# A change to a kernel

A Trainium2 kernel in Tile for eight cores. Each change is traced through the code before it is run; then its result is given, and at the end why.

## The inputs

From the reference program:

~~~python
kernel_name = 'mk_decoder_postln_d1_seqx_r8_1b6bd1'
~~~

The reference program's inputs, by name, type and shape, before any split over the cores:

~~~text
x: bfloat16 [4, 256, 256]
ctx_2048: bfloat16 [4, 1601, 256]
L0_attn_q_wei: bfloat16 [256, 256]
L0_attn_k_wei: bfloat16 [256, 256]
L0_attn_v_wei: bfloat16 [256, 256]
L0_attn_out_wei: bfloat16 [256, 256]
L0_xattn_wq: bfloat16 [256, 256]
L0_xattn_bq: bfloat16 [256]
L0_xattn_wkv: bfloat16 [512, 256]
L0_xattn_bkv: bfloat16 [512]
L0_xattn_wp: bfloat16 [256, 256]
L0_xattn_bp: bfloat16 [256]
L0_ffn_W1: bfloat16 [8, 256, 512]
L0_ffn_b1: bfloat16 [8, 512]
L0_ffn_W2: bfloat16 [8, 512, 512]
L0_ffn_b2: bfloat16 [8, 512]
L0_ffn_W3: bfloat16 [8, 512, 256]
L0_ffn_b3: bfloat16 [8, 256]
L0_ffn_Wg: bfloat16 [256, 8]
L0_ffn_bg: bfloat16 [8]
~~~

## The kernel

This version passes the check below.

~~~python
import concourse.bass as bass
import concourse.tile as tile
from concourse import mybir
F32 = mybir.dt.float32
BF = mybir.dt.bfloat16
I8 = mybir.dt.int8
ACTF = mybir.ActivationFunctionType
OP = mybir.AluOpType
AX = mybir.AxisListType
NKT = 13
NKEY = 1601
NEG = -66504.0
EPS = 1e-5
def input_shard_spec():
    return {
        "x": (("core_a", "core_b"), None, None),
        "ctx_2048": (("core_a", "core_b"), None, None),
    }
def kernel(tc, ins, outs):
    nc = tc.nc
    with tc.sbuf_pool(name="const", bufs=1) as cp, tc.sbuf_pool(name="work", bufs=1) as wk, \
            tc.sbuf_pool(name="rot", bufs=6) as rot, tc.psum_pool(name="ps", bufs=1) as ps:
        _body(tc, nc, ins, outs[0], cp, wk, rot, ps)
def _body(tc, nc, ins, out, cp, wk, rot, pspool):
    ET = mybir.EngineType
    uid = [0]
    def P(name, bank, n=1, dt=F32):
        uid[0] += 1
        return pspool.tile([128, n * (512 if dt == F32 else 1024)], dt, name=f"{name}{uid[0]}", offset=bank * 2048)
    mm = nc.tensor.matmul
    V = nc.vector
    S = nc.scalar
    G = nc.gpsimd
    x = ins["x"]
    ctx = ins["ctx_2048"]
    LNEXP = "natural_log_exp_and_others"
    def W(name, shape, dt=BF):
        return wk.tile(shape, dt, name=name)
    def C(name, shape, dt=BF):
        return cp.tile(shape, dt, name=name)
    def wsrc(name):
        return ins[name].rearrange("(c p) n -> p c n", p=128)
    man = tc.manual_schedule(engines={ET.PE, ET.Activation, ET.DVE, ET.Pool, ET.SP})
    with man:
        x_all = C("x_all", [128, 2, 256])
        kw, qw, vw = (C(n, [128, 2, 256]) for n in ("kw", "qw", "vw"))
        wkv = C("wkv", [128, 4, 256])
        ctx_s = C("ctx_s", [128, NKT, 256])
        ow, wq, wp = (C(n, [128, 2, 256]) for n in ("ow", "wq", "wp"))
        nc.sync.dma_start(out=x_all[:], in_=x[0].rearrange("(t p) d -> p t d", p=128))
        S.dma_start(out=qw[:], in_=wsrc("L0_attn_q_wei"))
        nc.sync.dma_start(out=kw[:], in_=wsrc("L0_attn_k_wei"))
        S.dma_start(out=vw[:], in_=wsrc("L0_attn_v_wei"))
        S.preload_act_table_set(LNEXP)
        nc.sync.dma_start(out=wkv[:], in_=wsrc("L0_xattn_wkv"))
        def ctx_load(a, b):
            nc.sync.dma_start(out=ctx_s[:, a:b, :], in_=ctx[0, a * 128:b * 128, :].rearrange("(k p) d -> p k d", p=128))
        ctx_load(0, 4)
        nc.sync.dma_start(out=wq[:], in_=wsrc("L0_xattn_wq"))
        nc.sync.dma_start(out=ow[:], in_=wsrc("L0_attn_out_wei"))
        ctx_load(4, 8)
        ctx_load(8, 12)
        nc.sync.dma_start(out=ctx_s[0:65, 12, :], in_=ctx[0, 1536:1601, :])
        nc.sync.dma_start(out=wp[:], in_=wsrc("L0_xattn_wp"))
        ident = C("ident", [128, 128])
        junk = C("junk", [128, 128])
        hmc = C("hmc", [128, 4])
        hm4 = C("hm4", [128, 4, 128])
        tri = C("tri", [128, 128])
        selx = C("selx", [128, 2, 128])
        vS = W("vS", [128, 2, 16, 17])
        V2 = W("V2", [128, NKT, 16, 17])
        pT0 = W("pT0", [128, 2, 2, 4, 2, 64])
        pT1 = W("pT1", [128, 2, 2, 4, 2, 64])
        b1p = C("b1p", [128, 4, 128])
        b2r = C("b2r", [32, 128])
        b2T = C("b2T", [128, 4, 2, 4])
        b3p = C("b3p", [128, 256])
        ones = C("ones", [128, 128])
        combp = C("combp", [128, 128])
        ust = C("ust", [128, 128])
        e8 = C("e8", [128, 8, 64])
        eps_t = C("eps_t", [128, 1], F32)
        V.memset(junk[:], 0.0)
        V.memset(ident[:], 1.0)
        V.memset(hmc[:], 1.0)
        V.memset(tri[:], 0.0)
        V.memset(ust[:], 1.0)
        V.memset(eps_t[:], EPS)
        V.memset(vS[:, :, :, 16:17], 1.0)
        V.memset(selx[:], 0.0)
        V.memset(pT1[:, :, :, :, 0, :], 0.0)
        V.memset(V2[:, :, :, 16:17], 1.0)
        V.memset(ones[:], 1.0)
        tpid = nc.tensor.partition_id()
        thalf = nc.tensor.snap(tpid % 2)
        G.affine_select(out=ident[:], in_=ident[:], pattern=[[-1, 128]], compare_op=OP.is_equal, fill=0.0,
                        base=0, channel_multiplier=1)
        for b0 in (0, 64):
            G.affine_select(out=hmc[b0:b0 + 64], in_=hmc[b0:b0 + 64], pattern=[[-16, 4]], compare_op=OP.is_ge, fill=0.0,
                            base=0, channel_multiplier=1)
            G.affine_select(out=hmc[b0:b0 + 64], in_=hmc[b0:b0 + 64], pattern=[[16, 4]], compare_op=OP.is_ge, fill=0.0,
                            base=15, channel_multiplier=-1)
        V.tensor_copy(out=hm4[:], in_=hmc[:].unsqueeze(2).to_broadcast([128, 4, 128]))
        G.affine_select(out=tri[:], in_=tri[:], pattern=[[1, 128]], compare_op=OP.is_ge, fill=NEG,
                        base=0, channel_multiplier=-1)
        ppid = G.partition_id()
        phalf = G.snap(ppid % 2)
        mk = C("mk", [128, 64])
        G.tensor_copy(out=mk[:], in_=tri[:, bass.ds(phalf * 64, 64)])
        for t in range(2):
            G.tensor_copy(out=selx[:, t, t * 64:t * 64 + 64], in_=ident[:, bass.ds(phalf * 64, 64)])
        bq = C("bq", [128, 2])
        bv = C("bv", [128, 256])
        bp = C("bp", [128, 256])
        bg = C("bg", [128, 8])
        wg = C("wg", [128, 2, 8])
        G.dma_start(out=bq[:], in_=ins["L0_xattn_bq"].rearrange("(c p) -> p c", p=128))
        G.dma_start(out=bv[:], in_=ins["L0_xattn_bkv"][None, 256:512].to_broadcast([128, 256]))
        G.dma_start(out=bp[:], in_=ins["L0_xattn_bp"][None, :].to_broadcast([128, 256]))
        G.dma_start(out=bg[:], in_=ins["L0_ffn_bg"][None, :].to_broadcast([128, 8]))
        G.dma_start(out=wg[:], in_=ins["L0_ffn_Wg"].rearrange("(c p) n -> p c n", p=128))
        G.affine_select(out=ust[:], in_=ust[:], pattern=[[1, 128]], compare_op=OP.is_gt, fill=0.0,
                        base=0, channel_multiplier=-1)
        iota1 = C("iota1", [128, 64])
        G.iota(iota1[:], pattern=[[1, 64]], base=1, channel_multiplier=0, allow_small_or_imprecise_dtypes=True)
        G.memset(e8[:], 1.0)
        G.affine_select(out=e8[:], in_=e8[:], pattern=[[-1, 8], [0, 64]], compare_op=OP.is_equal, fill=0.0,
                        base=0, channel_multiplier=1)
        for t in (b1p, b3p, combp):
            G.memset(t[:], 0.0)
        for e2 in range(2):
            G.dma_start(out=b1p[e2 * 4:e2 * 4 + 4], in_=ins["L0_ffn_b1"].rearrange("(q e) (c p) -> e c q p", e=2, p=128)[e2])
        G.dma_start(out=b2r[:], in_=ins["L0_ffn_b2"].rearrange("e (c p) -> (e c) p", p=128))
        G.dma_start(out=b3p[0:8, :], in_=ins["L0_ffn_b3"][:, :])
        W1 = C("W1", [128, 8, 2, 512])
        W2 = C("W2", [128, 8, 4, 512])
        W3 = C("W3", [128, 8, 4, 256])
        for e in range(8):
            nc.sync.dma_start(out=W1[:, e], in_=ins["L0_ffn_W1"][e].rearrange("(c p) h -> p c h", p=128))
            nc.sync.dma_start(out=W2[:, e], in_=ins["L0_ffn_W2"][e].rearrange("(c p) h -> p c h", p=128))
            nc.sync.dma_start(out=W3[:, e], in_=ins["L0_ffn_W3"][e].rearrange("(c p) h -> p c h", p=128))
        def warm(n, bank):
            w = P("warm", bank)
            for _ in range(n):
                mm(w[:], lhsT=junk[:], rhs=junk[:].unsqueeze(1).to_broadcast([128, 4, 128]), start=True, stop=True)
        def tr2(src, bank):
            tp = P("tp", bank, dt=BF)
            for c in range(2):
                nc.tensor.transpose(tp[:, c * 128:(c + 1) * 128], src[:, c * 128:(c + 1) * 128], ident[:])
            return tp
        def ev2(tp, name):
            t = W(name, [128, 2, 128])
            V.tensor_copy(out=t[:], in_=tp[:, 0:256].rearrange("p (c t) -> p c t", c=2))
            return t
        def rstd(mv, name):
            lv = W(name + "_lv", [128, 1], F32)
            rs = W(name + "_rs", [128, 1], F32)
            S.activation(out=lv[:], in_=mv[:, 1:2], func=ACTF.Ln, bias=eps_t[:])
            S.activation(out=rs[:], in_=lv[:], func=ACTF.Exp, scale=-0.5)
            return rs
        def moments(src, name):
            st = W(name + "_st", [128, 6], F32)
            mv = W(name + "_mv", [128, 2], F32)
            V.bn_stats(out=st[:], in_=src)
            V.bn_aggr(out=mv[:], in_=st[:])
            return mv
        def ln_apply(src, dst, mv, rs):
            V.tensor_scalar(out=dst, in0=src, scalar1=mv[:, 0:1], scalar2=rs[:], op0=OP.subtract, op1=OP.mult)
        def qdq(src, dst, i8, name, n):
            am = W(name + "_am", [128, n], F32)
            sc = W(name + "_sc", [128, n], F32)
            iv = W(name + "_iv", [128, n], F32)
            yield V.tensor_reduce(out=am[:], in_=src, axis=AX.X, op=OP.max, apply_absolute_value=True)
            yield V.tensor_scalar(out=sc[:], in0=am[:], scalar1=1.0 / 127.0, scalar2=1e-8, op0=OP.mult, op1=OP.max)
            yield V.reciprocal(out=iv[:], in_=sc[:])
            for i in range(n):
                yield V.tensor_scalar(out=i8[:, i], in0=src[:, i], scalar1=iv[:, i:i + 1], scalar2=None, op0=OP.mult)
            for i in range(n):
                yield V.tensor_scalar(out=dst[:, i], in0=i8[:, i], scalar1=-127.0, scalar2=sc[:, i:i + 1], op0=OP.max, op1=OP.mult)
        def run(gen):
            for _ in gen:
                pass
        wkvT = W("wkvT", [128, 2, 512])
        ctxT = W("ctxT", [128, 2, 1664])
        K2 = W("K2", [128, 2, 1664])
        kts = [list(range(4 * j, min(4 * j + 4, NKT))) for j in range(4)]
        cols = [512, 512, 512, 65]
        def wkv_tr(bank):
            tp = P("wkvt", bank, dt=BF)
            for c in range(2):
                for o in range(4):
                    nc.tensor.transpose(tp[:, c * 512 + o * 128: c * 512 + (o + 1) * 128], wkv[:, o, c * 128:(c + 1) * 128], ident[:])
            return tp
        def ctx_tr(j, bank):
            tp = P("ctxt", bank, dt=BF)
            for i, kt in enumerate(kts[j]):
                w = 65 if kt == 12 else 128
                for c in range(2):
                    nc.tensor.transpose(tp[:, c * 512 + i * 128: c * 512 + i * 128 + w], ctx_s[0:w, kt, c * 128:(c + 1) * 128], ident[0:w, 0:w])
            return tp
        def ctx_ev(j, tp):
            n = cols[j]
            S.copy(out=ctxT[:, :, j * 512: j * 512 + n], in_=tp[:].rearrange("p (c t) -> p c t", c=2)[:, :, 0:n])
        def k_proj(j, bank):
            kp = P("kp", bank, 2)
            n = cols[j]
            for g in range(2):
                for c in range(2):
                    mm(kp[:, g * 512: g * 512 + n], lhsT=wkvT[:, c, g * 128:(g + 1) * 128], rhs=ctxT[:, c, j * 512: j * 512 + n],
                       start=(c == 0), stop=(c == 1))
            return kp
        def k_evac(j, kp):
            n = cols[j]
            S.copy(out=K2[:, :, j * 512: j * 512 + n], in_=kp[:].rearrange("p (g t) -> p g t", g=2)[:, :, 0:n])
        def k_proj1(j, g, bank):
            kp = P("kp", bank)
            n = cols[j]
            for c in range(2):
                mm(kp[:, 0:n], lhsT=wkvT[:, c, g * 128:(g + 1) * 128], rhs=ctxT[:, c, j * 512: j * 512 + n], start=(c == 0), stop=(c == 1))
            V.tensor_copy(out=K2[:, g, j * 512: j * 512 + n], in_=kp[:, 0:n])
        def k_proj3(bank):
            kp = P("kp", bank)
            n = cols[3]
            for g in range(2):
                for c in range(2):
                    mm(kp[:, g * 65:g * 65 + n], lhsT=wkvT[:, c, g * 128:(g + 1) * 128], rhs=ctxT[:, c, 1536:1536 + n], start=(c == 0), stop=(c == 1))
            V.tensor_copy(out=K2[:, :, 1536:1536 + n], in_=kp[:, 0:130].rearrange("p (g t) -> p g t", g=2))
        def v_proj(kt, bank):
            vp = P("vp", bank)
            n = 1 if kt == 12 else 2
            w = 65 if kt == 12 else 128
            for i in range(n):
                for c in range(2):
                    mm(vp[0:w, i * 256:(i + 1) * 256], lhsT=ctxT[:, c, (kt + i) * 128: (kt + i) * 128 + w], rhs=wkvT[:, c, 256:512],
                       start=(c == 0), stop=(c == 1))
            V.tensor_tensor(out=V2[0:w, kt:kt + n, :, 0:16], in0=vp[0:w, 0:256 * n].rearrange("p (t h d) -> p t h d", h=16, d=16),
                            in1=bv[0:w, :].rearrange("p (h d) -> p h d", h=16).unsqueeze(1).to_broadcast([w, n, 16, 16]), op=OP.add)
        warm(3, 0)
        xT = W("xT", [128, 2, 256])
        for c in range(2):
            xt_ps = P("xt", 6 + c, dt=BF)
            for t in range(2):
                nc.tensor.transpose(xt_ps[:, t * 128:(t + 1) * 128], x_all[:, t, c * 128:(c + 1) * 128], ident[:])
            V.tensor_copy(out=xT[:, c], in_=xt_ps[:, 0:256])
        warm(1, 0)
        q_ps = [P("q", 6), P("q", 7)]
        xTo = xT[:].rearrange("p c (b u) -> p c b u", b=2)[:, :, :, bass.ds(thalf * 64, 64)]
        qbd = W("qbd", [128, 2, 2, 4, 64])
        for g in range(2):
            for c in range(2):
                mm(q_ps[g][:, 0:128], lhsT=qw[:, c, g * 128:(g + 1) * 128], rhs=xTo[:, c], start=(c == 0), stop=(c == 1))
            V.tensor_tensor(out=qbd[:, g], in0=q_ps[g][:, 0:128].rearrange("p (b i) -> p b i", b=2).unsqueeze(2).to_broadcast([128, 2, 4, 64]),
                            in1=hm4[:, :, 0:64].unsqueeze(1).to_broadcast([128, 2, 4, 64]), op=OP.mult)
        kT = W("kT", [128, 2, 256])
        k_ps = [P("k", 4), P("k", 5)]
        for g in range(2):
            for c in range(2):
                mm(k_ps[g][:, 0:256], lhsT=kw[:, c, g * 128:(g + 1) * 128], rhs=xT[:, c, :], start=(c == 0), stop=(c == 1))
            S.copy(out=kT[:, g], in_=k_ps[g][:, 0:256])
        s_t = [P("s0", 0, 2), P("s1", 2, 2), P("s2", 4, 2)]
        def self_scores(s, kt, blk, first):
            for g in range(2):
                for h in range(2):
                    mm(s[:, h * 512 + g * 256: h * 512 + (g + 1) * 256], lhsT=kT[h * 64:(h + 1) * 64, g, kt * 128:(kt + 1) * 128],
                       rhs=qbd[h * 64:(h + 1) * 64, g, blk], start=(first and g == 0), stop=(g == 1), skip_group_check=True)
        def self_exp(s, pT, blk):
            S.activation(out=pT[:, :, :, :, blk, :].rearrange("p h g j i -> p (h g j) i"), in_=s[:].rearrange("p (a i) -> p a i", i=64),
                         func=ACTF.Exp, scale=0.25)
        def mask(s):
            for h in range(2):
                mm(s[:, h * 512:(h + 1) * 512], lhsT=ident[:], rhs=mk[:].unsqueeze(1).to_broadcast([128, 8, 64]), start=True, stop=False, skip_group_check=True)
        mask(s_t[1])
        self_scores(s_t[0], 0, 1, True)
        self_exp(s_t[0], pT0, 1)
        self_scores(s_t[1], 0, 0, False)
        self_exp(s_t[1], pT0, 0)
        mask(s_t[2])
        self_scores(s_t[2], 1, 1, False)
        self_exp(s_t[2], pT1, 1)
        v_ps = P("v", 6)
        for t in range(2):
            for c in range(2):
                mm(v_ps[:, t * 256:(t + 1) * 256], lhsT=xT[:, c, t * 128:(t + 1) * 128], rhs=vw[:, c, :], start=(c == 0), stop=(c == 1))
        wqd = W("wqd", [128, 2, 256])
        i8w = W("i8w", [128, 2, 256], I8)
        run(qdq(wq[:], wqd[:], i8w[:], "wq", 2))
        V.tensor_copy(out=vS[:, :, :, 0:16], in_=v_ps[:].rearrange("p (t h d) -> p t h d", t=2, h=16))
        tpk = wkv_tr(7)
        S.copy(out=wkvT[:], in_=tpk[:].rearrange("p (c o) -> p c o", c=2))
        tp0 = ctx_tr(0, 0)
        ctx_ev(0, tp0)
        o_ps = P("o", 6)
        o3 = o_ps[:, 0:272].rearrange("p (h d) -> p h d", d=17)
        for t, pT in enumerate((pT0, pT1)):
            for h in range(16):
                mm(o3[:, h, :], lhsT=pT[:, h // 4 % 2, h // 8, h % 4], rhs=vS[:, t, h, :], start=(t == 0 and h == 0), stop=(t == 1),
                   skip_group_check=True)
        tp1 = ctx_tr(1, 1)
        ctx_ev(1, tp1)
        rden = W("rden", [128, 2, 16], F32)
        o_s = W("o_s", [128, 256])
        V.reciprocal(out=rden[:, 0], in_=o3[:, :, 16])
        V.tensor_tensor(out=o_s[:].rearrange("p (h d) -> p h d", h=16), in0=o3[:, :, 0:16],
                        in1=rden[:, 0].unsqueeze(2).to_broadcast([128, 16, 16]), op=OP.mult)
        tp = tr2(o_s, 3)
        oT = ev2(tp, "oT")
        a_ps = P("a", 7)
        for t in range(2):
            mm(a_ps[:, 0:256], lhsT=selx[:, t, :], rhs=x_all[:, t, :], start=(t == 0), stop=False)
        tpw = P("wqt", 6, dt=BF)
        for c in range(2):
            for o in range(2):
                nc.tensor.transpose(tpw[:, c * 256 + o * 128: c * 256 + (o + 1) * 128], wqd[:, o, c * 128:(c + 1) * 128], ident[:])
        for c in range(2):
            mm(a_ps[:, 0:256], lhsT=oT[:, c, :], rhs=ow[:, c, :], start=False, stop=(c == 1))
        kp0 = k_proj(0, 4)
        kp1 = k_proj(1, 0)
        tp2 = ctx_tr(2, 2)
        tp3 = ctx_tr(3, 6)
        warm(2, 3)
        mv1 = moments(a_ps[:, 0:256], "l1")
        rs1 = rstd(mv1, "l1")
        wqT = W("wqT", [128, 2, 256])
        S.copy(out=wqT[:], in_=tpw[:, 0:512].rearrange("p (c o) -> p c o", c=2))
        k_evac(0, kp0)
        k_evac(1, kp1)
        mx, mn, nd, D, Dv, kq, r8, r127, sx = (W("q1" + n, [128, 1], F32) for n in ("mx", "mn", "nd", "D", "Dv", "kq", "r8", "r127", "sx"))
        V.tensor_reduce(out=mx[:], in_=a_ps[:, 0:256], axis=AX.X, op=OP.max)
        V.tensor_reduce(out=mn[:], in_=a_ps[:, 0:256], axis=AX.X, op=OP.min)
        V.tensor_scalar(out=nd[:], in0=mx[:], scalar1=-1.0, scalar2=mv1[:, 0:1], op0=OP.mult, op1=OP.add)
        V.tensor_scalar(out=r8[:], in0=rs1[:], scalar1=1e8, scalar2=None, op0=OP.mult)
        V.scalar_tensor_tensor(out=D[:], in0=mn[:], scalar=mv1[:, 0:1], in1=nd[:], op0=OP.subtract, op1=OP.min)
        V.tensor_scalar(out=r127[:], in0=rs1[:], scalar1=-1.0 / 127.0, scalar2=None, op0=OP.mult)
        V.reciprocal(out=Dv[:], in_=D[:])
        V.tensor_scalar(out=sx[:], in0=D[:], scalar1=r127[:], scalar2=1e-8, op0=OP.mult, op1=OP.max)
        V.tensor_scalar(out=kq[:], in0=Dv[:], scalar1=-127.0, scalar2=r8[:], op0=OP.mult, op1=OP.min)
        i8 = W("i8", [128, 256], I8)
        x1q = W("x1q", [128, 256])
        V.tensor_scalar(out=i8[:], in0=a_ps[:, 0:256], scalar1=mv1[:, 0:1], scalar2=kq[:], op0=OP.subtract, op1=OP.mult)
        V.tensor_scalar(out=x1q[:], in0=i8[:], scalar1=-127.0, scalar2=sx[:], op0=OP.max, op1=OP.mult)
        tp = tr2(x1q, 3)
        x1T = ev2(tp, "x1T")
        warm(1, 0)
        ctx_ev(2, tp2)
        ctx_ev(3, tp3)
        q2_ps = [P("q2", 4), P("q2", 5)]
        q2T = W("q2T", [128, 2, 128])
        q2bd = W("q2bd", [128, 2, 4, 128])
        for g in range(2):
            for c in range(2):
                mm(q2_ps[g][:, 0:128], lhsT=wqT[:, c, g * 128:(g + 1) * 128], rhs=x1T[:, c, :], start=(c == 0), stop=(c == 1))
        warm(2, 0)
        for g in range(2):
            V.scalar_tensor_tensor(out=q2bd[:, g], in0=q2_ps[g][:, 0:128].unsqueeze(1).to_broadcast([128, 4, 128]),
                                   scalar=bq[:, g:g + 1], in1=hm4[:], op0=OP.add, op1=OP.mult)
        x1 = W("x1", [128, 256], F32)
        ln_apply(a_ps[:, 0:256], x1[:], mv1, rs1)
        steps = [(kt, g) for kt in range(NKT) for g in range(2)]
        pend = {}
        o2_ps = P("o2", 6)
        o23 = o2_ps[:, 0:272].rearrange("p (h d) -> p h d", d=17)
        def score(i):
            kt, g = steps[i]
            w = 65 if kt == 12 else 128
            s = P("sx", (i % 3) * 2, 2)
            for h in range(2):
                mm(s[0:w, h * 512:(h + 1) * 512], lhsT=K2[h * 64:(h + 1) * 64, g, kt * 128: kt * 128 + w], rhs=q2bd[h * 64:(h + 1) * 64, g],
                   start=True, stop=True)
            p = rot.tile([128, 8, 128], BF, name="p_x")
            S.activation(out=p[0:w], in_=s[0:w].rearrange("p (h i) -> p h i", h=8), func=ACTF.Exp, scale=0.25)
            pend[i] = p
        def av(i):
            kt, g = steps[i]
            w = 65 if kt == 12 else 128
            p = pend.pop(i)
            for h in range(8):
                mm(o23[:, g * 8 + h, :], lhsT=p[0:w, h, :], rhs=V2[0:w, kt, g * 8 + h, :], start=(i == 0 and h == 0), stop=(kt == NKT - 1),
                   skip_group_check=True)
        x1b = W("x1b", [128, 256], F32)
        x1h = W("x1h", [128, 256])
        x1l = W("x1l", [128, 256])
        G.tensor_tensor(out=x1b[:], in0=x1[:], in1=bp[:], op=OP.add)
        G.tensor_copy(out=x1h[:], in_=x1b[:])
        G.tensor_tensor(out=x1l[:], in0=x1b[:], in1=x1h[:], op=OP.subtract)
        wpd = W("wpd", [128, 2, 256])
        wpT = W("wpT", [128, 2, 256])
        cs = W("cs", [128, 8], F32)
        n = len(steps)
        for p in range(NKT):
            score(2 * p)
            score(2 * p + 1)
            if p in (2, 4, 6, 8, 9, 10, 11, 12):
                warm(2 if p >= 10 else 1, 7)
            if p in (0, 1, 3, 5, 7, 8, 9):
                v_proj((0, 1, 3, 5, 7, 8, 9).index(p) * 2, 7)
            if p in (2, 4):
                k_proj1(2, (p - 2) // 2, 7)
            if p == 6:
                k_proj3(7)
            if p == 11:
                tpw = P("wpt", 7, dt=BF)
                for c in range(2):
                    for o in range(2):
                        nc.tensor.transpose(tpw[:, c * 256 + o * 128: c * 256 + (o + 1) * 128], wpd[:, o, c * 128:(c + 1) * 128], ident[:])
                V.tensor_copy(out=wpT[:], in_=tpw[:, 0:512].rearrange("p (c o) -> p c o", c=2))
            if p == 9:
                run(qdq(wp[:], wpd[:], i8w[:], "wp", 2))
            if p == 10:
                tpb = P("b2t", 7, dt=BF)
                nc.tensor.transpose(tpb[:, 0:32], b2r[:], ident[0:32, 0:32])
                V.tensor_copy(out=b2T[:].rearrange("p q e c -> p (q e c)"), in_=tpb[:, 0:32])
            if p == 12:
                cs_ps = P("cs", 7)
                for c in range(2):
                    mm(cs_ps[:, 0:8], lhsT=ones[:], rhs=wg[:, c, :], start=(c == 0), stop=(c == 1))
                V.tensor_copy(out=cs[:], in_=cs_ps[:, 0:8])
            if p >= 1:
                if p >= 2:
                    av(2 * p - 3)
                av(2 * p - 2)
        av(n - 3)
        a2_ps = P("a2", 4)
        a2t_ps = P("a2t", 5)
        for j, t in enumerate((x1h, x1l)):
            mm(a2_ps[:, 0:256], lhsT=ident[:], rhs=t[:], start=(j == 0), stop=False)
        for j, t in enumerate((x1h, x1l)):
            for g in range(2):
                mm(a2t_ps[:, g * 128:(g + 1) * 128], lhsT=t[:, g * 128:(g + 1) * 128], rhs=ident[:], start=(j == 0 and g == 0), stop=False,
                   skip_group_check=True)
        av(n - 2)
        av(n - 1)
        h1_ps = [None] * 4
        h2_ps = [None] * 4
        def bias1(q, bank):
            h1_ps[q] = P("h1p", bank)
            mm(h1_ps[q][:], lhsT=b1p[:, q, :], rhs=e8[:], start=True, stop=False, skip_group_check=True)
        def bias2(q, banks):
            h2_ps[q] = [P("h2p", bk) for bk in banks]
            k = 2 // len(banks)
            for i, t in enumerate(h2_ps[q]):
                V.tensor_copy(out=t[:, 0:k * 256].rearrange("p (a s) -> p a s", s=64),
                              in_=b2T[:, q, i * k:(i + 1) * k].rearrange("p e c -> p (e c)").unsqueeze(2).to_broadcast([128, k * 4, 64]))
        V.reciprocal(out=rden[:, 1], in_=o23[:, :, 16])
        o2 = W("o2s", [128, 256], F32)
        V.tensor_tensor(out=o2[:].rearrange("p (h d) -> p h d", h=16), in0=o23[:, :, 0:16],
                        in1=rden[:, 1].unsqueeze(2).to_broadcast([128, 16, 16]), op=OP.mult)
        o2q = W("o2q", [128, 256])
        run(qdq(o2[:].unsqueeze(1), o2q[:].unsqueeze(1), i8[:].unsqueeze(1), "o2", 1))
        for q in range(4):
            bias1(q, q)
        warm(1, 6)
        warm(3, 7)
        tp = tr2(o2q, 7)
        o2T = ev2(tp, "o2T")
        bias2(0, [6])
        for g in range(2):
            for c in range(2):
                mm(a2t_ps[:, g * 128:(g + 1) * 128], lhsT=wpT[:, c, g * 128:(g + 1) * 128], rhs=o2T[:, c, :], start=False, stop=(c == 1),
                   skip_group_check=True)
        for c in range(2):
            mm(a2_ps[:, 0:256], lhsT=o2T[:, c, :], rhs=wpT[:, c, :], start=False, stop=(c == 1))
        a2T = W("a2T", [128, 2, 128])
        S.copy(out=a2T[:], in_=a2t_ps[:, 0:256].rearrange("p (g t) -> p g t", g=2))
        mv2 = moments(a2_ps[:, 0:256], "l2")
        rs2 = rstd(mv2, "l2")
        g_ps = P("g", 7)
        for c in range(2):
            mm(g_ps[:, 0:8], lhsT=a2T[:, c, :], rhs=wg[:, c, :], start=(c == 0), stop=(c == 1))
        warm(3, 5)
        nmean, nmr, nm, gd = (W(n, [128, 1], F32) for n in ("nmean", "nmr", "nm", "gd"))
        u, lg, m8, ge, slot = (W(n, [128, 8], F32) for n in ("u", "lg", "m8", "ge", "slot"))
        msk = W("msk", [128, 8])
        x2b = W("x2b", [128, 256])
        V.tensor_scalar(out=nmean[:], in0=mv2[:, 0:1], scalar1=-1.0, scalar2=None, op0=OP.mult)
        V.scalar_tensor_tensor(out=u[:], in0=cs[:], scalar=nmean[:], in1=g_ps[:, 0:8], op0=OP.mult, op1=OP.add)
        V.scalar_tensor_tensor(out=lg[:], in0=u[:], scalar=rs2[:], in1=bg[:], op0=OP.mult, op1=OP.add)
        V.tensor_tensor(out=nmr[:], in0=nmean[:], in1=rs2[:], op=OP.mult)
        S.activation(out=x2b[:], in_=a2_ps[:, 0:256], func=ACTF.Identity, scale=rs2[:], bias=nmr[:])
        V.max(out=m8[:], in_=lg[:])
        V.tensor_scalar(out=msk[:], in0=lg[:], scalar1=m8[:, 1:2], scalar2=None, op0=OP.is_ge)
        V.tensor_scalar(out=nm[:], in0=m8[:, 0:1], scalar1=-1.0, scalar2=None, op0=OP.mult)
        S.activation(out=ge[:], in_=lg[:], func=ACTF.Exp, bias=nm[:], accum_out=gd[:])
        S.preload_act_table(ACTF.Gelu)
        pos_ps = P("pos", 7)
        mm(pos_ps[:, 0:8], lhsT=ust[:], rhs=msk[:], start=True, stop=True)
        warm(2, 5)
        V.scalar_tensor_tensor(out=slot[:], in0=pos_ps[:, 0:8], scalar=1.0, in1=msk[:], op0=OP.add, op1=OP.mult)
        sel = W("sel", [128, 8, 64])
        xgT = W("xgT", [128, 4, 2, 2, 64])
        def mksel(q):
            es = slice(q * 2, q * 2 + 2)
            V.tensor_tensor(out=sel[:, es], in0=iota1[:].unsqueeze(1).to_broadcast([128, 2, 64]),
                            in1=slot[:, es].unsqueeze(2).to_broadcast([128, 2, 64]), op=OP.is_equal)
        xg_ps = [None] * 4
        def gather(q, bank):
            xg_ps[q] = P("xg", bank)
            for c in range(2):
                mm(xg_ps[q][:, c * 128:(c + 1) * 128], lhsT=x2b[:, c * 128:(c + 1) * 128], rhs=sel[:, 2 * q:2 * q + 2, :],
                   start=(c == 0), stop=(c == 1), skip_group_check=True)
        def gevac(q, eng):
            f = S.copy if eng is S else V.tensor_copy
            f(out=xgT[:, q].rearrange("p c e s -> p (c e s)"), in_=xg_ps[q][:, 0:256])
        h1 = W("h1", [128, 4, 2, 4, 64])
        h2 = W("h2", [128, 4, 2, 4, 64])
        eo = W("eo", [128, 4, 256])
        selT = W("selT", [128, 4, 128])
        combT = W("combT", [128, 128])
        rgd = W("rgd", [128, 1], F32)
        comb = W("comb", [128, 8], F32)
        selw = W("selw", [128, 8, 64])
        def l1(q):
            ps = h1_ps[q]
            for e2 in range(2):
                for m in range(4):
                    o = e2 * 256 + m * 64
                    for c in range(2):
                        mm(ps[:, o:o + 64], lhsT=W1[:, 2 * q + e2, c, m * 128:(m + 1) * 128], rhs=xgT[:, q, c, e2, :], start=False, stop=(c == 1), skip_group_check=True)
            S.activation(out=h1[:, q], in_=ps[:].rearrange("p (e c s) -> p e c s", e=2, c=4), func=ACTF.Gelu)
        def l2(q):
            nb = len(h2_ps[q])
            for e2 in range(2):
                ps = h2_ps[q][e2 if nb == 2 else 0]
                for m in range(4):
                    o = m * 64 + (e2 * 256 if nb == 1 else 0)
                    for c in range(4):
                        mm(ps[:, o:o + 64], lhsT=W2[:, 2 * q + e2, c, m * 128:(m + 1) * 128], rhs=h1[:, q, e2, c, :], start=False, stop=(c == 3), skip_group_check=True)
                if nb == 2:
                    S.activation(out=h2[:, q, e2], in_=ps[:, 0:256].rearrange("p (c s) -> p c s", c=4), func=ACTF.Gelu)
            if nb == 1:
                S.activation(out=h2[:, q], in_=h2_ps[q][0][:].rearrange("p (e c s) -> p e c s", e=2, c=4), func=ACTF.Gelu)
        def l3(q, bank):
            ps = P("eop", bank)
            for c in range(4):
                for e2 in range(2):
                    mm(ps[e2 * 64:(e2 + 1) * 64, 0:256], lhsT=h2[:, q, e2, c, :], rhs=W3[:, 2 * q + e2, c, :], start=(c == 0), stop=(c == 3), skip_group_check=True)
            V.tensor_copy(out=eo[:, q, :], in_=ps[:, 0:256])
        mksel(0)
        gather(0, 5)
        mksel(1)
        gather(1, 7)
        gevac(0, V)
        mksel(2)
        l1(0)
        gather(2, 5)
        gevac(1, V)
        mksel(3)
        l1(1)
        gather(3, 7)
        gevac(2, V)
        gevac(3, V)
        l1(2)
        l1(3)
        bias2(1, [0])
        bias2(2, [1])
        V.reciprocal(out=rgd[:], in_=gd[:])
        V.scalar_tensor_tensor(out=comb[:], in0=ge[:], scalar=rgd[:], in1=msk[:], op0=OP.mult, op1=OP.mult)
        V.tensor_tensor(out=selw[:], in0=sel[:], in1=comb[:].unsqueeze(2).to_broadcast([128, 8, 64]), op=OP.mult)
        V.tensor_copy(out=combp[:, 0:8], in_=comb[:])
        y_ps = P("y", 5)
        ln_apply(a2_ps[:, 0:256], y_ps[:, 0:256], mv2, rs2)
        bias2(3, [2, 3])
        l2(0)
        l2(1)
        tp = P("selt", 7, dt=BF)
        for q in range(4):
            nc.tensor.transpose(tp[:, q * 128:(q + 1) * 128], selw[:, 2 * q:2 * q + 2, :], ident[:])
        nc.tensor.transpose(tp[:, 512:640], combp[:], ident[:])
        V.tensor_copy(out=selT[:], in_=tp[:, 0:512].rearrange("p (q t) -> p q t", q=4))
        V.tensor_copy(out=combT[:], in_=tp[:, 512:640])
        l2(2)
        l3(0, 4)
        l3(1, 6)
        l3(2, 0)
        l2(3)
        S.preload_act_table_set(LNEXP)
        mm(y_ps[:, 0:256], lhsT=combT[:], rhs=b3p[:], start=False, stop=False, skip_group_check=True)
        for q in range(3):
            mm(y_ps[:, 0:256], lhsT=selT[:, q, :], rhs=eo[:, q, :], start=False, stop=False, skip_group_check=True)
        l3(3, 7)
        mm(y_ps[:, 0:256], lhsT=selT[:, 3, :], rhs=eo[:, 3, :], start=False, stop=True, skip_group_check=True)
        mv3 = moments(y_ps[:, 0:256], "l3")
        rs3 = rstd(mv3, "l3")
        y = W("y", [128, 256])
        ln_apply(y_ps[:, 0:256], y[:], mv3, rs3)
    every = W("every", [128, 8, 256])
    with tc.collective(replica_groups=[list(range(8))], shared_outs=[every[:]], sems=1) as cc:
        (recv,) = cc.sems
        inc = cc.remote_dma_broadcast_einops(every[:], y[:], remote_sem=recv, repeat="R p f -> S p R f")
        cc.wait_inc(recv, inc, acquire=[every[:]])
    ev = every[:].rearrange("p (b h) d -> p b h d", h=2)
    for h in range(2):
        for blk, eng in enumerate((nc.sync, nc.scalar)):
            r = blk * 128 + h * 64
            eng.dma_start(out=out[:, r:r + 64, :].rearrange("b p d -> p b d"), in_=ev[blk * 64:(blk + 1) * 64, :, h, :])
~~~

## The check

Each version is built for the chip and then run in the instruction-level simulator with its race detector on. The run must end, and the outputs must be finite and agree with the reference within bounds. A version can fail by a data race, a semaphore race, a deadlock, NaN or inf, wrong values, a read of memory that it has not written, or a refusal by the build. The simulator fills memory that was never written with NaN and refuses most reads of bytes that still belong to an earlier tile. Tile gives a tile its slot at its first write; tiles of one tag take their slots in the order in which the code first writes them, while other ready work may be reordered; a deadlock over slots is found when the kernel is built.

## Change 1, to the kernel above

~~~diff
--- before.py
+++ after.py
@@ -4,12 +4,13 @@
 F32 = mybir.dt.float32
 BF = mybir.dt.bfloat16
 I8 = mybir.dt.int8
+I32 = mybir.dt.int32
 ACTF = mybir.ActivationFunctionType
 OP = mybir.AluOpType
 AX = mybir.AxisListType
 NKT = 13
 NKEY = 1601
-NEG = -66504.0
+NEG_A, NEG_B = 408.0, -163.0
 EPS = 1e-5
 def input_shard_spec():
     return {
@@ -102,10 +103,11 @@
             G.affine_select(out=hmc[b0:b0 + 64], in_=hmc[b0:b0 + 64], pattern=[[16, 4]], compare_op=OP.is_ge, fill=0.0,
                             base=15, channel_multiplier=-1)
         V.tensor_copy(out=hm4[:], in_=hmc[:].unsqueeze(2).to_broadcast([128, 4, 128]))
-        G.affine_select(out=tri[:], in_=tri[:], pattern=[[1, 128]], compare_op=OP.is_ge, fill=NEG,
+        G.affine_select(out=tri[:], in_=tri[:], pattern=[[1, 128]], compare_op=OP.is_ge, fill=NEG_B,
                         base=0, channel_multiplier=-1)
         ppid = G.partition_id()
         phalf = G.snap(ppid % 2)
+        id408 = C("id408", [128, 128])
         mk = C("mk", [128, 64])
         G.tensor_copy(out=mk[:], in_=tri[:, bass.ds(phalf * 64, 64)])
         for t in range(2):
@@ -237,6 +239,7 @@
             V.tensor_tensor(out=V2[0:w, kt:kt + n, :, 0:16], in0=vp[0:w, 0:256 * n].rearrange("p (t h d) -> p t h d", h=16, d=16),
                             in1=bv[0:w, :].rearrange("p (h d) -> p h d", h=16).unsqueeze(1).to_broadcast([w, n, 16, 16]), op=OP.add)
         warm(3, 0)
+        V.tensor_scalar(out=id408[:], in0=ident[:], scalar1=NEG_A, scalar2=None, op0=OP.mult)
         xT = W("xT", [128, 2, 256])
         for c in range(2):
             xt_ps = P("xt", 6 + c, dt=BF)
@@ -269,7 +272,7 @@
                          func=ACTF.Exp, scale=0.25)
         def mask(s):
             for h in range(2):
-                mm(s[:, h * 512:(h + 1) * 512], lhsT=ident[:], rhs=mk[:].unsqueeze(1).to_broadcast([128, 8, 64]), start=True, stop=False, skip_group_check=True)
+                mm(s[:, h * 512:(h + 1) * 512], lhsT=id408[:], rhs=mk[:].unsqueeze(1).to_broadcast([128, 8, 64]), start=True, stop=False, skip_group_check=True)
         mask(s_t[1])
         self_scores(s_t[0], 0, 1, True)
         self_exp(s_t[0], pT0, 1)
@@ -559,7 +562,14 @@
         V.tensor_copy(out=combp[:, 0:8], in_=comb[:])
         y_ps = P("y", 5)
         ln_apply(a2_ps[:, 0:256], y_ps[:, 0:256], mv2, rs2)
-        bias2(3, [2, 3])
+        bias2(3, [2, 5])
+        okf = W("okf", [128, 40])
+        bad_f = W("bad_f", [1, 1], F32)
+        bad_i = W("bad_i", [1, 1], I32)
+        rd = rden[:].rearrange("p a h -> p (a h)")
+        V.tensor_scalar(out=okf[:, 0:32], in0=rd, scalar1=1e-30, scalar2=None, op0=OP.is_ge)
+        V.scalar_tensor_tensor(out=okf[:, 0:32], in0=rd, scalar=1e25, in1=okf[:, 0:32], op0=OP.is_le, op1=OP.mult)
+        V.tensor_scalar(out=okf[:, 32:40], in0=slot[:], scalar1=64.0, scalar2=None, op0=OP.is_le)
         l2(0)
         l2(1)
         tp = P("selt", 7, dt=BF)
@@ -568,6 +578,10 @@
         nc.tensor.transpose(tp[:, 512:640], combp[:], ident[:])
         V.tensor_copy(out=selT[:], in_=tp[:, 0:512].rearrange("p (q t) -> p q t", q=4))
         V.tensor_copy(out=combT[:], in_=tp[:, 512:640])
+        ok_ps = P("ok", 3)
+        mm(ok_ps[0:1, 0:40], lhsT=ones[:, 0:1], rhs=okf[:], start=True, stop=True)
+        V.tensor_reduce(out=bad_f[:], in_=ok_ps[0:1, 0:40], axis=AX.X, op=OP.add)
+        V.tensor_scalar(out=bad_i[:], in0=bad_f[:], scalar1=-1.0, scalar2=5120.0, op0=OP.mult, op1=OP.add)
         l2(2)
         l3(0, 4)
         l3(1, 6)
@@ -583,6 +597,123 @@
         rs3 = rstd(mv3, "l3")
         y = W("y", [128, 256])
         ln_apply(y_ps[:, 0:256], y[:], mv3, rs3)
+    bad = nc.values_load(bad_i[0:1, 0:1], min_val=0, max_val=5120)
+    with tc.If(bad > 0, preferred_fallthrough_block=False):
+        def softmax_pv(s, nk, oh, vsl):
+            nt = (nk + 127) // 128
+            V.tensor_reduce(out=mx_[:], in_=s, axis=AX.X, op=OP.max)
+            V.tensor_scalar(out=mx_[:], in0=mx_[:], scalar1=-0.25, scalar2=None, op0=OP.mult)
+            S.activation(out=f_p[:, 0:nk], in_=s, func=ACTF.Exp, scale=0.25, bias=mx_[:], accum_out=den[:])
+            tp = P("f_t", 4, 2, dt=BF)
+            for t in range(nt):
+                w = min(128, nk - t * 128)
+                nc.tensor.transpose(tp[0:w, t * 128:(t + 1) * 128], f_p[:, t * 128:t * 128 + w], ident[:])
+                V.tensor_copy(out=f_pT[0:w, t, :], in_=tp[0:w, t * 128:(t + 1) * 128])
+            o = P("f_o", 6)
+            for t in range(nt):
+                w = min(128, nk - t * 128)
+                mm(o[:, 0:16], lhsT=f_pT[0:w, t, :], rhs=vsl(t, w), start=(t == 0), stop=(t == nt - 1))
+            V.reciprocal(out=den[:], in_=den[:])
+            V.tensor_scalar(out=oh, in0=o[:, 0:16], scalar1=den[:], scalar2=None, op0=OP.mult)
+        mx_ = W("f_mx", [128, 1], F32)
+        den = W("f_den", [128, 1], F32)
+        f_p = W("f_p", [128, NKEY])
+        f_pT = W("f_pT", [128, NKT, 128])
+        negt = W("negt", [128, 128])
+        V.memset(negt[:], NEG_B)
+        for h in range(16):
+            g, hf, j = h // 8, h // 4 % 2, h % 4
+            r = slice(hf * 64, hf * 64 + 64)
+            s = P("f_s", 0)
+            for b in range(2):
+                q = slice(b * 64, b * 64 + 64)
+                mm(s[q, 0:256], lhsT=qbd[r, g, b, j, :], rhs=kT[r, g, :], start=True, stop=False, skip_group_check=True)
+                mm(s[q, b * 128:b * 128 + 128], lhsT=mk[:], rhs=id408[:], start=False, stop=True, skip_group_check=True)
+            mm(s[0:64, 128:256], lhsT=id408[:, 0:64], rhs=negt[:], start=False, stop=True, skip_group_check=True)
+            softmax_pv(s[:, 0:256], 256, o_s[:, h * 16:(h + 1) * 16], lambda t, w: vS[0:w, t, h, 0:16])
+        a_ps = P("f_a", 7)
+        for t in range(2):
+            mm(a_ps[:, 0:256], lhsT=selx[:, t, :], rhs=x_all[:, t, :], start=(t == 0), stop=False)
+        tp = tr2(o_s, 0)
+        V.tensor_copy(out=oT[:], in_=tp[:, 0:256].rearrange("p (c t) -> p c t", c=2))
+        for c in range(2):
+            mm(a_ps[:, 0:256], lhsT=oT[:, c, :], rhs=ow[:, c, :], start=False, stop=(c == 1))
+        mv = moments(a_ps[:, 0:256], "f1")
+        rs = rstd(mv, "f1")
+        ln_apply(a_ps[:, 0:256], x1[:], mv, rs)
+        run(qdq(x1[:].unsqueeze(1), x1q[:].unsqueeze(1), i8[:].unsqueeze(1), "fx", 1))
+        tp = tr2(x1q, 0)
+        V.tensor_copy(out=x1T[:], in_=tp[:, 0:256].rearrange("p (c t) -> p c t", c=2))
+        for g in range(2):
+            q2 = P("f_q2", 1 + g)
+            for c in range(2):
+                mm(q2[:, 0:128], lhsT=wqT[:, c, g * 128:(g + 1) * 128], rhs=x1T[:, c, :], start=(c == 0), stop=(c == 1))
+            V.scalar_tensor_tensor(out=q2bd[:, g], in0=q2[:, 0:128].unsqueeze(1).to_broadcast([128, 4, 128]),
+                                   scalar=bq[:, g:g + 1], in1=hm4[:], op0=OP.add, op1=OP.mult)
+        V.tensor_tensor(out=x1b[:], in0=x1[:], in1=bp[:], op=OP.add)
+        for h in range(16):
+            g, hf, j = h // 8, h // 4 % 2, h % 4
+            r = slice(hf * 64, hf * 64 + 64)
+            s = P("f_s", 0, 4)
+            for k in range(4):
+                w = cols[k]
+                mm(s[:, k * 512:k * 512 + w], lhsT=q2bd[r, g, j, :], rhs=K2[r, g, k * 512:k * 512 + w], start=True, stop=True)
+            softmax_pv(s[:, 0:NKEY], NKEY, o2[:, h * 16:(h + 1) * 16], lambda t, w: V2[0:w, t, h, 0:16])
+        run(qdq(o2[:].unsqueeze(1), o2q[:].unsqueeze(1), i8[:].unsqueeze(1), "fo", 1))
+        tp = tr2(o2q, 0)
+        V.tensor_copy(out=o2T[:], in_=tp[:, 0:256].rearrange("p (c t) -> p c t", c=2))
+        a2 = P("f_a2", 1)
+        for c in range(2):
+            mm(a2[:, 0:256], lhsT=o2T[:, c, :], rhs=wpT[:, c, :], start=(c == 0), stop=(c == 1))
+        V.tensor_tensor(out=x1[:], in0=a2[:, 0:256], in1=x1b[:], op=OP.add)
+        mv = moments(x1[:], "f2")
+        rs = rstd(mv, "f2")
+        ln_apply(x1[:], x1b[:], mv, rs)
+        V.tensor_copy(out=x2b[:], in_=x1b[:])
+        tp = tr2(x2b, 0)
+        V.tensor_copy(out=o2T[:], in_=tp[:, 0:256].rearrange("p (c t) -> p c t", c=2))
+        gp = P("f_g", 1)
+        for c in range(2):
+            mm(gp[:, 0:8], lhsT=o2T[:, c, :], rhs=wg[:, c, :], start=(c == 0), stop=(c == 1))
+        V.tensor_tensor(out=lg[:], in0=gp[:, 0:8], in1=bg[:], op=OP.add)
+        V.max(out=m8[:], in_=lg[:])
+        V.tensor_scalar(out=msk[:], in0=lg[:], scalar1=m8[:, 1:2], scalar2=None, op0=OP.is_ge)
+        V.tensor_scalar(out=nm[:], in0=m8[:, 0:1], scalar1=-1.0, scalar2=None, op0=OP.mult)
+        S.activation(out=ge[:], in_=lg[:], func=ACTF.Exp, bias=nm[:], accum_out=gd[:])
+        pp = P("f_pos", 2)
+        mm(pp[:, 0:8], lhsT=ust[:], rhs=msk[:], start=True, stop=True)
+        V.scalar_tensor_tensor(out=slot[:], in0=pp[:, 0:8], scalar=1.0, in1=msk[:], op0=OP.add, op1=OP.mult)
+        V.reciprocal(out=rgd[:], in_=gd[:])
+        V.scalar_tensor_tensor(out=comb[:], in0=ge[:], scalar=rgd[:], in1=msk[:], op0=OP.mult, op1=OP.mult)
+        V.tensor_copy(out=combp[:, 0:8], in_=comb[:])
+        tp = P("f_t", 0, dt=BF)
+        nc.tensor.transpose(tp[:, 0:128], combp[:], ident[:])
+        V.tensor_copy(out=combT[:], in_=tp[:, 0:128])
+        yp = P("f_y", 7)
+        mm(yp[:, 0:256], lhsT=combT[:], rhs=b3p[:], start=True, stop=False, skip_group_check=True)
+        for win in range(2):
+            V.tensor_tensor(out=sel[:], in0=iota1[:].unsqueeze(1).to_broadcast([128, 8, 64]),
+                            in1=slot[:].unsqueeze(2).to_broadcast([128, 8, 64]), op=OP.is_equal)
+            V.tensor_tensor(out=selw[:], in0=sel[:], in1=comb[:].unsqueeze(2).to_broadcast([128, 8, 64]), op=OP.mult)
+            V.tensor_scalar(out=slot[:], in0=slot[:], scalar1=64.0, scalar2=None, op0=OP.subtract)
+            tp = P("f_t", 0, dt=BF)
+            for q in range(4):
+                nc.tensor.transpose(tp[:, q * 128:(q + 1) * 128], selw[:, 2 * q:2 * q + 2, :], ident[:])
+            V.tensor_copy(out=selT[:], in_=tp[:, 0:512].rearrange("p (q t) -> p q t", q=4))
+            for q in range(4):
+                gather(q, 1)
+                gevac(q, V)
+                bias1(q, 2)
+                l1(q)
+                warm(1, 3)
+                bias2(q, [3])
+                l2(q)
+                l3(q, 4)
+                mm(yp[:, 0:256], lhsT=selT[:, q, :], rhs=eo[:, q, :], start=False, stop=(win == 1 and q == 3), skip_group_check=True)
+        V.tensor_tensor(out=x1b[:], in0=yp[:, 0:256], in1=x1b[:], op=OP.add)
+        mv = moments(x1b[:], "f3")
+        rs = rstd(mv, "f3")
+        ln_apply(x1b[:], y[:], mv, rs)
     every = W("every", [128, 8, 256])
     with tc.collective(replica_groups=[list(range(8))], shared_outs=[every[:]], sems=1) as cc:
         (recv,) = cc.sems
~~~

### Trace

1. The hunks, in order.
 - Constants: `I32` is added, and `NEG` becomes `NEG_A, NEG_B = 408.0, -163.0`.
 - `tri` is filled with `NEG_B`; a new tile `id408` [128,128] bf16 appears.
 - `id408` is written by `V.tensor_scalar` from `ident`, after `warm(3, 0)`.
 - `mask` uses `id408` as lhsT.
 - `bias2(3, [2, 3])` becomes `bias2(3, [2, 5])`. `okf` [128,40], `bad_f` and `bad_i` are added, with three Vector writes of `okf`.
 - `ok_ps` takes bank 3, with one matmul, one reduce and one conversion to int32.
 - After the manual schedule: `values_load` and a `tc.If` holding a slow path, which reuses banks 0 to 7 and writes `y`.

2. Mask. `ident` is 1 on the diagonal, so `id408` holds 408 there, exact in bf16 (51 × 8). -163 needs 8 significant bits and is exact too. 408 × -163 = -66504, the old `NEG`. Is `id408` written before its read? `V.tensor_scalar(out=id408[:]...` precedes `mask(s_t[1])` in the code, and both name the same tile, so the dependency is tracked. The old single value would round in bf16, but exp(0.25 × about -66504) is 0 either way. Values there hold.

3. Check counters. `rd` is [128,32], all float32. Columns 0:32 of `okf` are written by the first instruction and rewritten by the second; columns 32:40 by the third. `slot` is written after `pos_ps`, earlier on Vector, and `rden[:, 0]` and `rden[:, 1]` are both written by then. The matmul contracts 128 partitions of ones into 40 columns: at most 128 × 40 = 5120, which matches the constant 5120. `ok_ps[0:1, 0:40]` is read by Vector from PSUM, which is legal, and `bad_i` lands in SBUF. No unwritten byte is read.

4. Bank 3. Its previous holder is `h1_ps[3]` (`bias1(q, q)` with q = 3), last read by the Gelu of `l1(3)`. `ok_ps` is first written after that, and it no longer meets `h2_ps[3]`, since that tile left bank 3. Bank 3 closes.

5. Bank 5, the other half of that move. Who holds it when `bias2(3, [2, 5])` runs? The history is:
 - `gather(0, 5)` and `gather(2, 5)`, evacuated by `gevac(0, V)` and `gevac(2, V)`.
 - Then `y_ps = P("y", 5)` and `ln_apply(a2_ps[:, 0:256], y_ps[:, 0:256], mv2, rs2)`, which places the normalised residual in bytes 10240 to 11263 of each partition.
 - The very next line is `bias2(3, [2, 5])`.

 In it, `k = 2 // 2 = 1`. The i = 0 tile is bank 2, columns 0:256; the i = 1 tile is bank 5, columns 0:256. These are the same 1024 bytes that `ln_apply` just wrote.

6. Is `y` dead by then? Its later accessors are `mm(y_ps[:, 0:256], lhsT=combT[:], ...start=False...`, three matmuls with `selT`, the final one with `stop=True`, `moments(y_ps...)` and `ln_apply(y_ps[:, 0:256], y[:], mv3, rs3)`. All come after `l2(3)`. So `y` stays live from its first write to the end of the block, across the whole life of the second `h2_ps[3]` tile.

7. What follows from that overlap? A tile gets its place at its first write, and the earlier tile on those bytes must be released by all its accessors. The first write of the second `h2p` tile is `V.tensor_copy(out=t[:, 0:k * 256]...` on Vector. Release of `y` needs the last `ln_apply(y_ps...)`, also on Vector and later in the manually ordered stream. In that manual order the later instruction cannot pass the blocked copy. A second cycle runs through TensorE: `l2(3)` waits on that copy, and the `y_ps` matmuls sit behind `l2(3)` in a manual order.
 Neither chain has an outside event that frees bank 5.

8. Could the overlap be let through as plain aliasing instead? Then the bias copy would erase the residual, `l2(3)` would accumulate the second expert's hidden sums there, and the y matmuls would add to those; the result would be wrong values or a refused read. No branch gives a right answer, because the residual kept in `y_ps` exists nowhere else on the fast path. The slow path recomputes it only when `bad > 0`.

9. Remaining banks. `h2_ps[0]` is 6, `h2_ps[1]` is 0, `h2_ps[2]` is 1, and `selt` is 7 after `xg` 3 was evacuated. `l3(0, 4)` follows the last read of `a2_ps`; `l3(1, 6)` and `l3(2, 0)` follow the Gelu reads; `l3(3, 7)` follows the `selT` and `combT` copies. None of these overlaps a live tile. Only bank 5 does.

10. Slow path, briefly. `f_t` in bf16 over banks 4 and 5 holds 2048 columns against 13 × 128 = 1664. `f_s` over four banks holds 2048 against 1601. Outputs at partitions 0 and 64 match the column tiles. In the last trip w = 65, and `f_pT[0:65, 12]` is written before it is read. `gather`, `l1`, `l2` and `l3` use banks 1, 2, 3 and 4 in turn, and `f_y` keeps 7 alone. New SBUF is about 7 KiB, mainly `f_p` at 3202 bytes and `f_pT` at 3328; this is small growth. Nothing here comes before the fault in step 7.

11. Weighing. The mask split, the counters and the branch close. Bank 5 is asked for by `h2_ps[3]` while `y_ps` must live past the consumers of `h2_ps[3]`. That holds on every schedule, and it is met when slots are given. The forecast is a cyclic wait over bank 5, found when the kernel is built; wrong values or a refused read would follow only if the overlap were tolerated.

Verdict before the run: it deadlocks (chance of passing: 4 in 100).

### Result

The version deadlocked.

~~~text
concourse.bass_interp.DeadlockException: Deadlock detected!
Tile h2p100_1113 (needed by I-1115, InstTensorCopy from kernel.py::445) is waiting for a slot of tag 'offset=10240 bytes=2048 bufs=1 align_bytes=32' of pool 'ps' (bufs=1); all of that tag's slots are held by y98_1110.
If the tiles on a line above must be live at the same time, raise bufs= for their tag or give some of them another tag.
If tiles on the same bytes must be live at the same time, give one of them other bytes, for example with offset= or a larger ring window.
Core 0, ins I-1119, InstTensorScalarPtr from kernel.py::570 deadlocked waiting for instruction I-1115, InstTensorCopy from kernel.py::445 to start in instruction I-1119
Core 0, ins I-1120, InstTensorScalarPtr from kernel.py::571 deadlocked waiting for instruction I-1119, InstTensorScalarPtr from kernel.py::570 to complete in instruction I-1120
Core 0, ins I-1121, InstTensorScalarPtr from kernel.py::572 deadlocked waiting for instruction I-1120, InstTensorScalarPtr from kernel.py::571 to start in instruction I-1121
Core 0, ins I-1194, InstTensorCopy from kernel.py::579 deadlocked waiting for instruction I-1121, InstTensorScalarPtr from kernel.py::572 to start in instruction I-1194
Core 0, ins I-1195, InstTensorCopy from kernel.py::580 deadlocked waiting for instruction I-1194, InstTensorCopy from kernel.py::579 to start in instruction I-1195
Core 0, ins I-1197, InstMatmult from kernel.py::582 deadlocked waiting for instruction I-1120, InstTensorScalarPtr from kernel.py::571 to complete in instruction I-1197
Core 0, ins I-1197, InstMatmult from kernel.py::582 deadlocked waiting for instruction I-1121, InstTensorScalarPtr from kernel.py::572 to complete in instruction I-1197
Core 0, ins I-1198, InstTensorReduce from kernel.py::583 deadlocked waiting for instruction I-1197, InstMatmult from kernel.py::582 to complete in instruction I-1198
[cut]
~~~

## Trying a fix

Steps 5 to 7 found this. Tile `h2p100_1113` is the second `h2_ps[3]` tile, asked for by I-1115; `y98_1110` is `y_ps`, holding offset 10240, bank 5. The repair returns `h2_ps[3]` to bank 3 and gives `ok_ps` bank 4, free between `a2_ps` and `l3(0, 4)`.

~~~diff
--- before.py
+++ after.py
@@ -563,5 +563,5 @@
         y_ps = P("y", 5)
         ln_apply(a2_ps[:, 0:256], y_ps[:, 0:256], mv2, rs2)
-        bias2(3, [2, 5])
+        bias2(3, [2, 3])
         okf = W("okf", [128, 40])
         bad_f = W("bad_f", [1, 1], F32)
@@ -579,5 +579,5 @@
         V.tensor_copy(out=selT[:], in_=tp[:, 0:512].rearrange("p (q t) -> p q t", q=4))
         V.tensor_copy(out=combT[:], in_=tp[:, 512:640])
-        ok_ps = P("ok", 3)
+        ok_ps = P("ok", 4)
         mm(ok_ps[0:1, 0:40], lhsT=ones[:, 0:1], rhs=okf[:], start=True, stop=True)
         V.tensor_reduce(out=bad_f[:], in_=ok_ps[0:1, 0:40], axis=AX.X, op=OP.add)
~~~

Bank 4's last `a2_ps` reader is `ln_apply` into `y_ps`, before the `ok_ps` matmul; the reduce releases bank 4 before `l3(0, 4)`, which begins with `start=True`. Bank 3 is again held only by `h1_ps[3]` and then `h2_ps[3]`, with its written-bits set by `bias1`. The remaining risk is the slow path and `values_load`; their banks and shapes recount cleanly, so a pass is likely. Chance of passing: 86 in 100.

The patched version passed the check.

The pass confirms that bank 3 for `h2_ps[3]` and bank 4 for `ok_ps` remove the cyclic wait; the patched version was not run on a chip. The patch cures the fault. It gives up the move to bank 5, and `l3(0, 4)` now also waits for the `ok_ps` reduce. Bank 7, after the `combT` copy, is another place for `ok_ps`. "held only by" is false: `tr2(x1q, 3)` and others use bank 3 earlier.

## Why change 1 failed

The rule is that tiles placed on the same bytes hold them one at a time: the later tile's first write waits for the last access of the earlier one, so that access must not stand behind the write in its own engine's manual order, nor depend on the write or on work behind it. The rule comes from the message's lines on slots and from the offsets that `P` gives. Before the change these lines were protected by `[2, 3]`, because both banks are done with after `l1(3)`.

On a chip. The build stops while the instructions are being ordered, so no program exists and nothing reaches a chip.

The trace in hindsight. The forecast was right, for the right cause. Steps 5 to 7 decided it.

Step 8's question whether the overlap would be let through is settled by the message: the slot is refused. Its branches of wrong values or a refused read were not run. One sentence of step 8 is false: it says that the residual in `y_ps` exists nowhere else on the fast path, but `x2b` holds the same normalised values, rounded to bf16. No fast-path line adds `x2b` to the output, so the forecast does not change.

Step 4's bank 3 claim was sound for that version, but only because `h2_ps[3]` had left that bank; the patched version therefore had to move `ok_ps` too. The patched version builds with step 10's slow path in it and passes, but no printed result says whether a run entered that arm, so its values are not shown to be right.

To carry over. When a change moves a PSUM tile placed by explicit offset to another bank, list the tiles that come before and after it on that bank's bytes, and check that each tile's last access, read or write, does not stand behind the next tile's first write in its own engine's manual order, nor depend on that write or on work behind it.
